# Filler matmuls on the tensor engine around the first group's x transposes during setup

A Trainium2 kernel in raw Bass, reviewed for correctness before it was run.

## The reference

~~~python
import numpy as np
import jax
import jax.numpy as jnp
def _softmax(x, axis=-1):
    return jax.nn.softmax(x, axis=axis)
def _gelu(x):
    return jax.nn.gelu(x, approximate=True)
def _silu(x):
    return jax.nn.silu(x)
def _sigmoid(x):
    return jax.nn.sigmoid(x)
def _layernorm(x, axis=-1, eps=1e-05):
    m = jnp.mean(x, axis=axis, keepdims=True)
    v = jnp.var(x, axis=axis, keepdims=True)
    return (x - m) / jnp.sqrt(v + eps)
def _scatter_add(tgt, idx, src, axis=0):
    return tgt.at[idx].add(src)
def _segment_sum(src, seg, n):
    return jax.ops.segment_sum(src, seg, n)
kernel_name = 'mk_prb_d1_jaxref_r8_35386a'
def setup_inputs(seed: int=0):
    np.random.seed(seed)
    _w = jnp.asarray
    def _L0_attn_setup():
        import jax, jax.numpy as jnp
        import numpy as np
        B, T, V = (4, 512, 128)
        NB = 64
        C = 32
        key = jax.random.key(seed)
        ks = jax.random.split(key, 8)
        return {'x': jax.random.normal(ks[0], (B, T, V), dtype=jnp.float32), 'basis': jax.random.normal(ks[1], (V, 2 * NB), dtype=jnp.float32), 'q_coeffs': jax.random.normal(ks[2], (C, 2 * NB), dtype=jnp.float32) * 0.02, 'k_coeffs': jax.random.normal(ks[3], (C, 2 * NB), dtype=jnp.float32) * 0.02, 'v_coeffs': jax.random.normal(ks[4], (C, 2 * NB), dtype=jnp.float32) * 0.02, 'o_coeffs': jax.random.normal(ks[5], (C, 2 * NB), dtype=jnp.float32) * 0.02, 'decay_logit': jnp.float32(3.0), 'out_scale': jnp.float32(0.1)}
    _L0_attn_in = _L0_attn_setup()
    def _L0_ffn_setup():
        import jax, jax.numpy as jnp
        import numpy as np
        B, S, H, I, E, K = (4, 256, 128, 512, 4, 2)
        def _layer_norm(h, g, b, eps=1e-05):
            mu = h.mean(-1, keepdims=True)
            var = ((h - mu) ** 2).mean(-1, keepdims=True)
            return (h - mu) * jax.lax.rsqrt(var + eps) * g + b
        key = jax.random.key(seed)
        ks = jax.random.split(key, 24)
        rn = lambda k, shape, s=0.02: jax.random.normal(k, shape, dtype=jnp.float32) * s
        z = lambda shape: jnp.zeros(shape, jnp.float32)
        o = lambda shape: jnp.ones(shape, jnp.float32)
        return {'x': rn(ks[0], (B, S, H), 1.0), 'router_w': rn(ks[1], (H, E)), 'router_b': z((E,)), 'load_balancer': o((E,)), 'sw_w1': rn(ks[2], (H, I)), 'sw_w3': rn(ks[3], (H, I)), 'sw_w2': rn(ks[4], (I, H)), 'me_eq_w': rn(ks[5], (H, H)), 'me_eq_b': z((H,)), 'me_wv': rn(ks[6], (H, H)), 'me_bv': z((H,)), 'me_wo': rn(ks[7], (H, H)), 'me_bo': z((H,)), 'me_c1w': rn(ks[8], (H, 2 * H)), 'me_c1b': z((2 * H,)), 'me_c2w': rn(ks[9], (2 * H, H)), 'me_c2b': z((H,)), 'ce_syn_w': rn(ks[10], (H, H)), 'ce_syn_b': z((H,)), 'ce_wv': rn(ks[11], (H, H)), 'ce_bv': z((H,)), 'ce_wo': rn(ks[12], (H, H)), 'ce_bo': z((H,)), 'ce_n1g': o((H,)), 'ce_n1b': z((H,)), 'ce_f1w': rn(ks[13], (H, 2 * H)), 'ce_f1b': z((2 * H,)), 'ce_f2w': rn(ks[14], (2 * H, H)), 'ce_f2b': z((H,)), 'ce_n2g': o((H,)), 'ce_n2b': z((H,)), 'ce_gen_w': rn(ks[15], (H, H)), 'ce_gen_b': z((H,)), 'ml_w1': rn(ks[16], (H, I)), 'ml_b1': z((I,)), 'ml_w2': rn(ks[17], (I, H)), 'ml_b2': z((H,))}
    _L0_ffn_in = _L0_ffn_setup()
    _d = {'L0_attn_x': _L0_attn_in['x'], 'L0_attn_basis': _L0_attn_in['basis'], 'L0_attn_q_coeffs': _L0_attn_in['q_coeffs'], 'L0_attn_k_coeffs': _L0_attn_in['k_coeffs'], 'L0_attn_v_coeffs': _L0_attn_in['v_coeffs'], 'L0_attn_o_coeffs': _L0_attn_in['o_coeffs'], 'L0_attn_decay_logit': _L0_attn_in['decay_logit'], 'L0_attn_out_scale': _L0_attn_in['out_scale'], 'L0_ffn_router_w': _L0_ffn_in['router_w'], 'L0_ffn_router_b': _L0_ffn_in['router_b'], 'L0_ffn_load_balancer': _L0_ffn_in['load_balancer'], 'L0_ffn_sw_w1': _L0_ffn_in['sw_w1'], 'L0_ffn_sw_w3': _L0_ffn_in['sw_w3'], 'L0_ffn_sw_w2': _L0_ffn_in['sw_w2'], 'L0_ffn_me_eq_w': _L0_ffn_in['me_eq_w'], 'L0_ffn_me_eq_b': _L0_ffn_in['me_eq_b'], 'L0_ffn_me_wv': _L0_ffn_in['me_wv'], 'L0_ffn_me_bv': _L0_ffn_in['me_bv'], 'L0_ffn_me_wo': _L0_ffn_in['me_wo'], 'L0_ffn_me_bo': _L0_ffn_in['me_bo'], 'L0_ffn_me_c1w': _L0_ffn_in['me_c1w'], 'L0_ffn_me_c1b': _L0_ffn_in['me_c1b'], 'L0_ffn_me_c2w': _L0_ffn_in['me_c2w'], 'L0_ffn_me_c2b': _L0_ffn_in['me_c2b'], 'L0_ffn_ce_syn_w': _L0_ffn_in['ce_syn_w'], 'L0_ffn_ce_syn_b': _L0_ffn_in['ce_syn_b'], 'L0_ffn_ce_wv': _L0_ffn_in['ce_wv'], 'L0_ffn_ce_bv': _L0_ffn_in['ce_bv'], 'L0_ffn_ce_wo': _L0_ffn_in['ce_wo'], 'L0_ffn_ce_bo': _L0_ffn_in['ce_bo'], 'L0_ffn_ce_n1g': _L0_ffn_in['ce_n1g'], 'L0_ffn_ce_n1b': _L0_ffn_in['ce_n1b'], 'L0_ffn_ce_f1w': _L0_ffn_in['ce_f1w'], 'L0_ffn_ce_f1b': _L0_ffn_in['ce_f1b'], 'L0_ffn_ce_f2w': _L0_ffn_in['ce_f2w'], 'L0_ffn_ce_f2b': _L0_ffn_in['ce_f2b'], 'L0_ffn_ce_n2g': _L0_ffn_in['ce_n2g'], 'L0_ffn_ce_n2b': _L0_ffn_in['ce_n2b'], 'L0_ffn_ce_gen_w': _L0_ffn_in['ce_gen_w'], 'L0_ffn_ce_gen_b': _L0_ffn_in['ce_gen_b'], 'L0_ffn_ml_w1': _L0_ffn_in['ml_w1'], 'L0_ffn_ml_b1': _L0_ffn_in['ml_b1'], 'L0_ffn_ml_w2': _L0_ffn_in['ml_w2'], 'L0_ffn_ml_b2': _L0_ffn_in['ml_b2']}
    _x0 = _d['L0_attn_x']
    _d['L0_attn_x'] = jax.random.normal(jax.random.fold_in(jax.random.key(seed), 1), (16, 512, 128), dtype=_x0.dtype)
    del _x0
    return _d
def reference(L0_attn_x, L0_attn_basis, L0_attn_q_coeffs, L0_attn_k_coeffs, L0_attn_v_coeffs, L0_attn_o_coeffs, L0_attn_decay_logit, L0_attn_out_scale, L0_ffn_router_w, L0_ffn_router_b, L0_ffn_load_balancer, L0_ffn_sw_w1, L0_ffn_sw_w3, L0_ffn_sw_w2, L0_ffn_me_eq_w, L0_ffn_me_eq_b, L0_ffn_me_wv, L0_ffn_me_bv, L0_ffn_me_wo, L0_ffn_me_bo, L0_ffn_me_c1w, L0_ffn_me_c1b, L0_ffn_me_c2w, L0_ffn_me_c2b, L0_ffn_ce_syn_w, L0_ffn_ce_syn_b, L0_ffn_ce_wv, L0_ffn_ce_bv, L0_ffn_ce_wo, L0_ffn_ce_bo, L0_ffn_ce_n1g, L0_ffn_ce_n1b, L0_ffn_ce_f1w, L0_ffn_ce_f1b, L0_ffn_ce_f2w, L0_ffn_ce_f2b, L0_ffn_ce_n2g, L0_ffn_ce_n2b, L0_ffn_ce_gen_w, L0_ffn_ce_gen_b, L0_ffn_ml_w1, L0_ffn_ml_b1, L0_ffn_ml_w2, L0_ffn_ml_b2):
    def _L0_attn_ref(x, basis, q_coeffs, k_coeffs, v_coeffs, o_coeffs, decay_logit, out_scale):
        import jax, jax.numpy as jnp
        import numpy as np
        B, T, V = (4, 512, 128)
        NB = 64
        C = 32
        q_w = basis @ q_coeffs.T
        k_w = basis @ k_coeffs.T
        v_w = basis @ v_coeffs.T
        o_w = basis @ o_coeffs.T
        queries = x @ q_w
        keys = x @ k_w
        values = x @ v_w
        scores = jnp.einsum('btc,bsc->bts', queries, keys)
        decay = jax.nn.sigmoid(decay_logit)
        t = x.shape[1]
        pos = jnp.arange(t)
        diff = pos[None, :] - pos[:, None]
        causal = (diff > 0).astype(x.dtype)
        decay_weights = decay ** jnp.maximum(diff - 1, 0).astype(x.dtype) * causal
        scores = scores * decay_weights[None]
        retrieved = jnp.einsum('bts,bsc->btc', scores, values)
        return retrieved @ o_w.T * out_scale
    def _L0_ffn_ref(x, router_w, router_b, load_balancer, sw_w1, sw_w3, sw_w2, me_eq_w, me_eq_b, me_wv, me_bv, me_wo, me_bo, me_c1w, me_c1b, me_c2w, me_c2b, ce_syn_w, ce_syn_b, ce_wv, ce_bv, ce_wo, ce_bo, ce_n1g, ce_n1b, ce_f1w, ce_f1b, ce_f2w, ce_f2b, ce_n2g, ce_n2b, ce_gen_w, ce_gen_b, ml_w1, ml_b1, ml_w2, ml_b2):
        import jax, jax.numpy as jnp
        import numpy as np
        B, S, H, I, E, K = (4, 256, 128, 512, 4, 2)
        def _layer_norm(h, g, b, eps=1e-05):
            mu = h.mean(-1, keepdims=True)
            var = ((h - mu) ** 2).mean(-1, keepdims=True)
            return (h - mu) * jax.lax.rsqrt(var + eps) * g + b
        logits = jnp.einsum('bsh,he->bse', x, router_w) + router_b + load_balancer
        rw, sel = jax.lax.top_k(logits, K)
        rw = jax.nn.softmax(rw, axis=-1)
        e0 = jax.nn.silu(x @ sw_w1) * (x @ sw_w3) @ sw_w2
        eq = x @ me_eq_w + me_eq_b
        sym = (eq @ me_wv + me_bv) @ me_wo + me_bo
        e1 = jax.nn.gelu(sym @ me_c1w + me_c1b, approximate=False) @ me_c2w + me_c2b
        syn = x @ ce_syn_w + ce_syn_b
        attn = (syn @ ce_wv + ce_bv) @ ce_wo + ce_bo
        h2 = _layer_norm(syn + attn, ce_n1g, ce_n1b)
        ff = jax.nn.relu(h2 @ ce_f1w + ce_f1b) @ ce_f2w + ce_f2b
        h2 = _layer_norm(h2 + ff, ce_n2g, ce_n2b)
        e2 = h2 @ ce_gen_w + ce_gen_b
        e3 = jax.nn.gelu(x @ ml_w1 + ml_b1, approximate=False) @ ml_w2 + ml_b2
        stack = jnp.stack([e0, e1, e2, e3], axis=2)
        gathered = jnp.take_along_axis(stack, sel[..., None], axis=2)
        return (rw[..., None] * gathered).sum(axis=2)
    x = L0_attn_x
    xn = _layernorm(x, axis=-1)
    x = x + _L0_attn_ref(xn, L0_attn_basis, L0_attn_q_coeffs, L0_attn_k_coeffs, L0_attn_v_coeffs, L0_attn_o_coeffs, L0_attn_decay_logit, L0_attn_out_scale) + _L0_ffn_ref(xn, L0_ffn_router_w, L0_ffn_router_b, L0_ffn_load_balancer, L0_ffn_sw_w1, L0_ffn_sw_w3, L0_ffn_sw_w2, L0_ffn_me_eq_w, L0_ffn_me_eq_b, L0_ffn_me_wv, L0_ffn_me_bv, L0_ffn_me_wo, L0_ffn_me_bo, L0_ffn_me_c1w, L0_ffn_me_c1b, L0_ffn_me_c2w, L0_ffn_me_c2b, L0_ffn_ce_syn_w, L0_ffn_ce_syn_b, L0_ffn_ce_wv, L0_ffn_ce_bv, L0_ffn_ce_wo, L0_ffn_ce_bo, L0_ffn_ce_n1g, L0_ffn_ce_n1b, L0_ffn_ce_f1w, L0_ffn_ce_f1b, L0_ffn_ce_f2w, L0_ffn_ce_f2b, L0_ffn_ce_n2g, L0_ffn_ce_n2b, L0_ffn_ce_gen_w, L0_ffn_ce_gen_b, L0_ffn_ml_w1, L0_ffn_ml_b1, L0_ffn_ml_w2, L0_ffn_ml_b2)
    return x
_drawn_inputs = setup_inputs
def setup_inputs(seed=0):
    import zlib
    import numpy as np
    out = dict(_drawn_inputs(seed))
    spreads = {'L0_ffn_router_b': (0.0, 0.8),
     'L0_ffn_load_balancer': (1.0, 0.6),
     'L0_ffn_me_eq_b': (0.0, 0.8),
     'L0_ffn_me_bv': (0.0, 0.8),
     'L0_ffn_me_bo': (0.0, 2.0),
     'L0_ffn_me_c1b': (0.0, 2.0),
     'L0_ffn_me_c2b': (0.0, 2.0),
     'L0_ffn_ce_syn_b': (0.0, 2.0),
     'L0_ffn_ce_bv': (0.0, 2.0),
     'L0_ffn_ce_bo': (0.0, 2.0),
     'L0_ffn_ce_n1g': (1.0, 0.6),
     'L0_ffn_ce_n1b': (0.0, 2.0),
     'L0_ffn_ce_f1b': (0.0, 2.0),
     'L0_ffn_ce_f2b': (0.0, 2.0),
     'L0_ffn_ce_n2g': (1.0, 0.6),
     'L0_ffn_ce_n2b': (0.0, 2.0),
     'L0_ffn_ce_gen_b': (0.0, 2.0),
     'L0_ffn_ml_b1': (0.0, 2.0),
     'L0_ffn_ml_b2': (0.0, 2.0)}
    factors = {'L0_ffn_router_w': 8.0,
     'L0_ffn_sw_w1': 8.0,
     'L0_ffn_sw_w3': 8.0,
     'L0_ffn_sw_w2': 8.0,
     'L0_ffn_me_eq_w': 8.0,
     'L0_ffn_me_wv': 8.0,
     'L0_ffn_me_wo': 8.0,
     'L0_ffn_me_c1w': 8.0,
     'L0_ffn_me_c2w': 8.0,
     'L0_ffn_ce_syn_w': 49.815,
     'L0_ffn_ce_wv': 47.562,
     'L0_ffn_ce_wo': 46.484,
     'L0_ffn_ce_f1w': 45.824,
     'L0_ffn_ce_f2w': 34.381,
     'L0_ffn_ce_gen_w': 26.579,
     'L0_ffn_ml_w1': 8.0,
     'L0_ffn_ml_w2': 8.0}
    for name, (base, spread) in spreads.items():
        noise = np.random.default_rng([zlib.crc32(name.encode()), seed]).standard_normal(out[name].shape)
        drawn = base * np.exp(spread * noise) if base else spread * noise
        out[name] = jnp.asarray(drawn.astype(out[name].dtype))
    for name, factor in factors.items():
        out[name] = (out[name] * factor).astype(out[name].dtype)
    return out
~~~

## The kernel before

This version passed the check below.

Parts that the change does not touch are left out, as marked.

~~~python
from contextlib import ExitStack
import concourse.bass as bass
from concourse import mybir
F32 = mybir.dt.float32
F32R = mybir.dt.float32r
I32 = mybir.dt.int32
ALU = mybir.AluOpType
ACT = mybir.ActivationFunctionType
AX = mybir.AxisListType
P = 128
GROUPS = 16
T = 512
NT = T // P
PAIRS = GROUPS // 2
C = 32
E = 4
I = 512
EPS = 1e-5
DMA_INC = 16
LOADS = [
    [("ce_x0", P + 1), ("ce_wv", P), ("ce_wo", P)],
    [("basisT", P), ("qkT", 4 * C), ("vcT", C), ("ocT", C), ("router", E)],
# ... lines 23 to 27 left out
COL, LOAD_OF, SPAN = {}, {}, []
# ... lines 29 to 36 left out
WCOLS = _at
VECS = ["me_bv", "me_bo", "me_c1b0", "me_c1b1", "ce_bv", "ce_bo", "n1g", "n1b", "f1b0", "f1b1", "f2b",
        "n2g", "n2b", "ml_b10", "ml_b11", "ml_b12", "ml_b13", "ml_b2"]
ROWS = {"gen_b": (0, P), "router_b": (P, E), "balancer": (P + E, E), "decay_logit": (P + 2 * E, 1),
        "out_scale": (P + 2 * E + 1, 1), "me_c2b": (P + 2 * E + 2, P)}
RCOLS = 2 * (P + E + 1)
# ... lines 43 to 46 left out
SCOLS = _at
WEIGHT_SPLITS = [(SPLIT["w1"], "sw_w1", 2 * I), (SPLIT["ml"], "ml_w1", I + 2 * P), (SPLIT["f2"], "f2w", 2 * P)]
FIRST_SPLITS = 2
EX_BANK = {3: 0, 0: 1, 2: 1, 1: 0}
TOKW = 2 * P + E
ZEROTH = T - 2
DIAGONALS = T + P - 1
UNITS = ([f"tok{t}" for t in range(NT)] + ["a0", "b0", "c0", "c1", "c2", "c3"]
         + [f"sc{t}" for t in range(NT)] + ["a1", "b1", "f1_0", "f1_1", "a2", "b2", "a3", "b3", "f2", "m0", "m1", "ut"])
NU = len(UNITS)
BANKS = 4
assert 2 * NU % BANKS == 0
class Group:
    def __init__(self, pair, off):
        self.pair, self.off = pair, off
        self.par = off % 2
    def next(self):
        return Group(self.pair, self.off + 1)
    def prev(self):
        return Group(self.pair, self.off - 1)
    def count(self, per, n):
        return self.pair * (2 * per) + (self.off * per + n)
# ... lines 69 to 81 left out
def build(nc: bass.Bass, x: bass.AP, weights: bass.AP, vecs: bass.AP, rows: bass.AP, out: bass.AP):
    with ExitStack() as ctx:
        def sb(name, shape, dt=F32):
            return ctx.enter_context(nc.sbuf_tensor(name, shape, dt))
        def sem(name):
            return ctx.enter_context(nc.semaphore(name))
        W = sb("W", [P, WCOLS])
        VEC = sb("VEC", [P, len(VECS)])
        ROW = sb("ROW", [P, RCOLS])
        WH = sb("WH", [P, SCOLS], F32R)
        WL = sb("WL", [P, SCOLS], F32R)
        TH = sb("TH", [P, TOKW], F32R)
        TL = sb("TL", [P, TOKW], F32R)
        tokb = sb("tokb", [P, P + E])
        ident = sb("ident", [P, P])
        center = sb("center", [P, P])
        me_b = sb("me_b", [P, 2])
# ... lines 99 to 112 left out
        X = [sb(f"X{k}", [P, NT, P]) for k in range(2)]
        OUT = [sb(f"OUT{k}", [P, NT, P]) for k in range(2)]
# ... lines 115 to 120 left out
        Q = sb("Q", [3 * C, T], F32R)
        K = sb("K", [3 * C, T], F32R)
# ... lines 123 to 153 left out
        S = [ctx.enter_context(nc.psum_tensor(f"S{b}", [P, T], F32)) for b in range(BANKS)]
        TR = ctx.enter_context(nc.psum_tensor("TR", [P, T], F32))
        EX = [ctx.enter_context(nc.psum_tensor(f"EX{b}", [P, NT, P], F32)) for b in range(2)]
        ATT = ctx.enter_context(nc.psum_tensor("ATT", [P, NT, P], F32))
# ... lines 158 to 217 left out
        ALL = [S[0], S[1], S[2], S[3], EX[0], EX[1], ATT]
        flat = [b[:, :] if len(b.shape) == 2 else b[:, :, :].rearrange("p t n -> p (t n)") for b in ALL]
        FIRST = ["ce1", "vT", "oT", "qk", "ce", "ce_b", "vo"]
        MM = FIRST + ["me1", "gen", "me2", "gen_b", "ml_b", "me", "me_b"]
        TAKEN = [name for name in MM if name not in ("ce1", "vT", "oT")]
        SETUP_EX = {"me1": 1, "gen": 0, "me2": 1, "gen_b": 0, "ml_b": 0, "me": 1, "me_b": 1}
        bank_of = [n % len(ALL) if n < len(FIRST) else ALL.index(EX[SETUP_EX[MM[n]]]) for n in range(len(MM))]
        def prod(name, rows_=P, cols=P):
            if name == "me_b":
                return flat[bank_of[MM.index("me")]][:, 2 * P:2 * P + 2]
            return flat[bank_of[MM.index(name)]][0:rows_, 0:cols]
        block = ctx.enter_context(nc.Block())
        def turns(eng, turn, tail):
            turn(Group(0, 0), True, False)
            turn(Group(0, 1), False, False)
            with eng.Fori(1, PAIRS - 1) as i:
                turn(Group(i, 0), False, False)
                turn(Group(i, 1), False, False)
            turn(Group(PAIRS - 1, 0), False, False)
            turn(Group(PAIRS - 1, 1), False, True)
            tail(Group(PAIRS - 1, 1))
        @block.sync
        def _(sp):
            def load_x(g):
                sp.dma_start(X[g.par][:, :, :], x[g.index()].rearrange("(t p) h -> p t h", p=P)) \
                    .then_inc(x_loaded[g.par], DMA_INC)
            load_x(Group(0, 0))
            for n, (a, b) in enumerate(SPAN):
                sp.dma_start(W[:, a:b], weights[:, a:b]).then_inc(w_loaded[n], DMA_INC)
            load_x(Group(0, 1))
            for name in ("gen_b", "me_c2b"):
                at, width = ROWS[name]
# ... lines 250 to 259 left out
            def turn(g, first, last):
                if not first:
                    store(g.prev())
                if two_more(g):
                    sp.wait_ge(att_added, g.count(1, 1))
                    load_x(Group(g.pair, g.off + 2))
            turns(sp, turn, store)
            for k in range(2):
                sp.wait_ge(out_stored[k], DMA_INC * PAIRS)
        @block.gpsimd
        def _(pool):
# ... lines 271 to 279 left out
            const(pool.memset(b2_rows[:, :].bitcast(F32), 0.0))
            const(pool.memset(ident[:, :], 0.0))
            const(pool.affine_select(out=ident[:, :], in_=ident[:, :], compare_op=ALU.not_equal, fill=1.0, base=0,
                                     pattern=[[-1, P]], channel_multiplier=1))
            const(pool.tensor_scalar(center[:, :], ident[:, :], 1.0, -1.0 / P, ALU.mult, ALU.add))
            const(pool.memset(earlier[:, :, :], 0.0))
            for e in range(1, E):
# ... lines 287 to 296 left out
            def norm_x(g):
                pool.wait_ge(x_stats, g.count(1, 1))
                norm("x", X[g.par], xn, x_normed)
            norm_x(Group(0, 0))
            def low_weights(splits):
                for n in splits:
                    first_col, name, width = WEIGHT_SPLITS[n]
                    pool.wait_ge(split_high, n + 1)
                    src = w(name, 0, width)
                    cols = slice(first_col, first_col + width)
                    pool.tensor_tensor(WL[:, cols], src, WH[:, cols], ALU.subtract).then_inc(split_low, 1)
            low_weights(range(FIRST_SPLITS))
            def turn(g, first, last):
# ... lines 310 to 320 left out
                if two_more(g):
                    norm_x(Group(g.pair, g.off + 2))
            def root_u(g):
                pool.wait_ge(u_stats, g.count(1, 1))
# ... lines 325 to 329 left out
        def _(act):
# ... lines 331 to 349 left out
            act.copy(ce_x1[:, :], prod("ce1")).then_inc(ce_linked, 1)
            act.activation(bcast[:, 0, :], prod("ce1", cols=P + 1)[:, P:P + 1].broadcast_to([P, P]), ACT.Identity,
                           bias=vec("ce_bv")).then_inc(ce_linked, 1)
            act.wait_ge(setup_mm, MM.index("vT") + 1)
# ... lines 354 to 357 left out
            act.wait_ge(setup_mm, MM.index("ce") + 1)
            act.copy(WH[:, SPLIT["qk"]:SPLIT["qk"] + 4 * C], prod("qk", cols=4 * C)).then_inc(fold_high, 1)
            act.copy(TH[:, P:2 * P], prod("ce")).then_inc(fold_high, 1)
            act.wait_ge(setup_mm, MM.index("vo") + 1)
            act.copy(TH[:, 0:P], prod("vo")).then_inc(fold_high, 1)
            high_weights(0)
            take_x(Group(0, 0))
            high_weights(1)
            act.wait_ge(w_loaded[LOAD_OF["gen_w"]], DMA_INC)
# ... lines 367 to 414 left out
        def _(dve):
# ... lines 416 to 444 left out
            assert step[0] == DECAY_STEPS
            x_moments(Group(0, 0))
            taken = [0]
            def product(name):
# ... lines 449 to 457 left out
            dve.wait_ge(fold_high, 1)
            took(dve.tensor_tensor(WL[:, qk], prod("qk", cols=4 * C), WH[:, qk], ALU.subtract))
            product("ce")
            dve.wait_ge(fold_high, 2)
# ... lines 462 to 469 left out
            def x_low(g):
                dve.wait_ge(x_high, g.count(1, 1))
                dve.tensor_tensor(xl[g.par][:, :], TR[:, :], xh[g.par][:, :], ALU.subtract).then_inc(x_split, 1)
            x_low(Group(0, 0))
            dve.wait_ge(vec_loaded, DMA_INC)
            def fold_first():
                dve.wait_ge(w_loaded[LOAD_OF["me_x0"]], DMA_INC)
                product("me1")
                dve.tensor_scalar(me_x1[:, P:P + 1], prod("me1", cols=P + 1)[:, P:P + 1], vec("me_bv"), None, ALU.add)
                took(dve.tensor_copy(me_x1[:, 0:P], prod("me1")))
                product("gen")
                took(dve.tensor_copy(gen_c[:, :], prod("gen")))
            def fold_second():
                product("me2")
                dve.tensor_scalar(me_x2[:, P:P + 1], prod("me2", cols=P + 1)[:, P:P + 1], vec("me_bo"), None, ALU.add)
                took(dve.tensor_copy(me_x2[:, 0:P], prod("me2")))
                product("gen_b")
# ... lines 487 to 492 left out
                    dst = b2_rows[at:at + 1, :].rearrange("p (t n) -> p t n", t=NT)
                    high = b2_high[at:at + 1, :].unsqueeze(1).broadcast_to([1, NT, P])
                    full = prod("ml_b")[at:at + 1, :].unsqueeze(1).broadcast_to([1, NT, P])
                    if what == "high":
                        dve.tensor_copy(dst, high)
                    else:
                        took(dve.tensor_tensor(dst, full, high, ALU.subtract))
            def fold_last():
                me = slice(SPLIT["me"], SPLIT["me"] + 2 * P)
                product("me")
                dve.wait_ge(setup_mm, len(MM))
                link(dve.tensor_copy(WH[:, me], prod("me", cols=2 * P)))
                took(dve.tensor_tensor(WL[:, me], prod("me", cols=2 * P), WH[:, me], ALU.subtract))
                product("me_b")
                took(dve.tensor_tensor(me_b[:, :], prod("me_b", cols=2),
                                       VEC[:, VECS.index("me_c1b0"):VECS.index("me_c1b0") + 2], ALU.add))
            def mix(g, n, e):
                dve.wait_ge(ex_ready, g.count(E, n))
                for t in range(NT):
                    ins = dve.scalar_tensor_tensor(out=OUT[g.par][:, t, :], in0=EX[EX_BANK[e]][:, t, :],
                                                   scalar=coef[g.par][:, t, e:e + 1], in1=OUT[g.par][:, t, :],
                                                   op0=ALU.mult, op1=ALU.add)
                ins.then_inc(ex_taken, 1)
            def expert2_scale(g):
                dve.wait_ge(u_rstd, g.count(1, 1))
                dve.wait_ge(ex_ready, g.count(E, 4))
                for t in range(NT):
                    ins = dve.scalar_tensor_tensor(out=e2[:, t, :], in0=EX[EX_BANK[2]][:, t, :],
                                                   scalar=rstd["u"][:, t:t + 1], in1=gen_bias[:, :],
                                                   op0=ALU.mult, op1=ALU.add)
                ins.then_inc(ex_taken, 1)
            def expert1(g):
                dve.wait_ge(ex_taken, g.count(E, 2))
                mix(g, 3, 1)
            def expert2_add(g):
                dve.wait_ge(ex_taken, g.count(E, 4))
                for t in range(NT):
                    ins = dve.scalar_tensor_tensor(out=OUT[g.par][:, t, :], in0=e2[:, t, :],
                                                   scalar=coef[g.par][:, t, 2:3], in1=OUT[g.par][:, t, :],
                                                   op0=ALU.mult, op1=ALU.add)
                ins.then_inc(out_ready, 1)
            def u_moments(g):
                dve.wait_ge(unit_ready, g.count(NU, NU))
                for t in range(NT):
                    ins = dve.bn_stats(stats["u"][:, t, :], S[g.bank("ut")][:, t * P:(t + 1) * P])
                ins.then_inc(released[g.bank("ut")], 1)
            def u_combine(g):
                dve.drain()
                for t in range(NT):
                    ins = dve.bn_aggr(mv["u"][:, t, :], stats["u"][:, t, :])
                ins.then_inc(u_stats, 1)
            def expert0(g):
                dve.wait_ge(ex_taken, g.count(E, 1))
                mix(g, 2, 0)
            def turn(g, first, last):
                def unit(name):
                    dve.wait_ge(unit_ready, g.count(NU, UNITS.index(name) + 1))
                    return S[g.bank(name)], released[g.bank(name)]
                if not first:
                    u_moments(g.prev())
                for t in range(NT):
                    dve.wait_ge(z_taken, g.count(NT, t + 1))
                    dve.tensor_tensor(pl[:, t, :], S[g.bank(f"tok{t}")][:, P:TOKW], tokb[:, :], ALU.add) \
                        .then_inc(released[g.bank(f"tok{t}")], 1)
                for t in range(NT):
                    b = g.bank(f"tok{t}")
                    dve.wait_ge(released[b], g.uses_before(f"tok{t}") + 1)
                    dve.bn_stats(stats["c"][:, t, :], pl[:, t, 0:P])
                dve.drain()
                for t in range(NT):
                    ins = dve.bn_aggr(mv["c"][:, t, :], stats["c"][:, t, :])
                ins.then_inc(c_stats, 1)
                def masked_scores():
                    for s in range(NT):
                        n = (s + 1) * P
                        sc, free = unit(f"sc{s}")
                        dve.tensor_tensor(pr[:, s, 0:n], sc[:, 0:n], mask[:, T - n:T], ALU.mult).then_inc(free, 1)
                def silu(j):
                    dve.wait_ge(th_ready, g.count(4, j + 1))
                    a, a_free = S[g.bank(f"a{j}")], released[g.bank(f"a{j}")]
                    dve.scalar_tensor_tensor(out=gate[:, j, :], in0=th[:, j, :], scalar=1.0, in1=a[:, :],
                                             op0=ALU.add, op1=ALU.mult).then_inc(a_free, 1)
                    b, b_free = unit(f"b{j}")
                    dve.wait_ge(a_free, g.uses_before(f"a{j}") + 1)
                    dve.tensor_tensor(hid[0][:, j, :], gate[:, j, :], b[:, :], ALU.mult).then_inc(b_free, 1)
                dve.wait_ge(qk_high, g.count(2, 1))
                dve.tensor_tensor(Q[C:2 * C, :], qk_bank[C:2 * C, :], Q[C:2 * C, :], ALU.subtract)
                silu(0)
                dve.wait_ge(qk_high, g.count(2, 2))
                dve.tensor_tensor(K[2 * C:3 * C, :], qk_bank[3 * C:4 * C, :], K[C:2 * C, :], ALU.subtract) \
                    .then_inc(qk_split, 1)
                if first:
                    x_moments(g.next())
                    dve.wait_ge(mask_loaded, DMA_INC)
                masked_scores()
                if first:
                    fold_first()
                if not first:
                    expert0(g.prev())
                    u_combine(g.prev())
                dve.wait_ge(h2_high, g.count(1, 1))
                dve.tensor_tensor(h2l[:, :], h2[:, :], h2h[:, :], ALU.subtract).then_inc(h2_low, 1)
                silu(1)
                if first:
                    fold_second()
                rs = [0]
                def route(ins):
                    rs[0] += 1
                    ins.then_inc(route_step, 1)
                    dve.wait_ge(route_step, g.count(ROUTE_STEPS, rs[0]))
                logit = pl[:, :, P:P + E]
                mine = logit.unsqueeze(3).broadcast_to([P, NT, E, E])
                other = logit.unsqueeze(2).broadcast_to([P, NT, E, E])
                route(dve.tensor_tensor(same[:, :, :, :], other, mine, ALU.is_equal))
                route(dve.tensor_tensor(same[:, :, :, :], same[:, :, :, :],
                                        earlier[:, :, :].unsqueeze(1).broadcast_to([P, NT, E, E]), ALU.mult))
                route(dve.tensor_tensor(more[:, :, :, :], other, mine, ALU.is_gt))
                route(dve.tensor_tensor(more[:, :, :, :], more[:, :, :, :], same[:, :, :, :], ALU.add))
                route(dve.tensor_reduce(rank[:, :, :], more[:, :, :, :], AX.X, ALU.add))
                route(dve.scalar_tensor_tensor(out=top[:, :, :], in0=rank[:, :, :], scalar=1.5, in1=logit,
                                               op0=ALU.is_lt, op1=ALU.mult))
                route(dve.tensor_reduce(topsum[:, :], top[:, :, :], AX.X, ALU.add))
                dve.scalar_tensor_tensor(out=lean[:, :, :], in0=topsum[:, :].unsqueeze(2).broadcast_to([P, NT, E]),
                                         scalar=-0.5, in1=logit, op0=ALU.mult, op1=ALU.add).then_inc(lean_ready, 1)
                route(dve.tensor_scalar(half[:, :, :], rank[:, :, :], 1.5, 0.5, ALU.is_lt, ALU.mult))
                if first:
                    fold_bias3()
                else:
                    expert1(g.prev())
                    expert2_scale(g.prev())
                wait(dve, out_stored[g.par], g.half(DMA_INC, 0))
                dve.wait_ge(att_ready, g.count(1, 1))
                dve.tensor_tensor(OUT[g.par][:, :, :], ATT[:, :, :], X[g.par][:, :, :], ALU.add) \
                    .then_inc(att_added, 1)
                silu(2)
                dve.wait_ge(tlean_ready, g.count(1, 1))
                route(dve.scalar_tensor_tensor(out=coef[g.par][:, :, :], in0=tlean[:, :, :], scalar=1.0,
                                               in1=half[:, :, :], op0=ALU.add, op1=ALU.mult))
                assert rs[0] == ROUTE_STEPS
                silu(3)
                if first:
                    fold_last()
                else:
                    expert2_add(g.prev())
                f2, free = unit("f2")
                dve.scalar_tensor_tensor(out=u[:, :], in0=f2[:, :], scalar=vec("f2b"), in1=h2[:, :],
                                         op0=ALU.add, op1=ALU.add).then_inc(free, 1)
                dve.wait_ge(att_added, g.count(1, 1))
                for t in range(NT):
                    ins = dve.scalar_tensor_tensor(out=OUT[g.par][:, t, :], in0=row("me_c2b"),
                                                   scalar=coef[g.par][:, t, 1:2], in1=OUT[g.par][:, t, :],
                                                   op0=ALU.mult, op1=ALU.add)
                ins.then_inc(bias1_added, 1)
                if not last:
                    x_low(g.next())
                dve.wait_ge(bias1_added, g.count(1, 1))
                mix(g, 1, 3)
                if two_more(g):
                    x_moments(Group(g.pair, g.off + 2))
            def tail(g):
                u_moments(g)
                u_combine(g)
                expert0(g)
                expert1(g)
                expert2_scale(g)
                expert2_add(g)
            turns(dve, turn, tail)
        @block.tensor
        def _(pe):
            done = [0]
            def setup(name, n_out, lhsT, rhs=None, rows_=P):
                assert MM[done[0]] == name
                before = [n for n in range(done[0]) if bank_of[n] == bank_of[done[0]]]
                if before:
                    after(MM[before[-1]])
                pairs = ((lhsT, rhs),) if rhs is not None else lhsT
                for n, (a, b) in enumerate(pairs):
                    ins = pe.matmul(prod(name, rows_, n_out), a, b, start=(n == 0), stop=(n == len(pairs) - 1))
                ins.then_inc(setup_mm, 1)
                done[0] += 1
            def after(name):
                pe.wait_ge(setup_took, TAKEN.index(name) + 1)
            pe.wait_ge(w_loaded[LOAD_OF["ce_x0"]], DMA_INC)
            setup("ce1", P + 1, w("ce_wv"), w("ce_x0"))
            pe.wait_ge(w_loaded[LOAD_OF["basisT"]], DMA_INC)
            setup("vT", P, w("vcT"), w("basisT"), C)
            setup("oT", P, w("ocT"), w("basisT"), C)
            setup("qk", 4 * C, w("basisT"), w("qkT"))
            pe.wait_ge(pool_const, POOL_CONSTS)
            pe.wait_ge(ce_linked, 2)
            setup("ce", P, ((ce_x1[:, :], w("ce_wo")), (w("ce_x0", 0, P), ident[:, :])))
            pe.wait_ge(ce_linked, 3)
            setup("ce_b", P, ((bcast[:, 0, :], w("ce_wo")), (bcast[:, 3, :], ident[:, :])))
            pe.wait_ge(setup_act, 2)
            setup("vo", P, vT[:, :], oT[:, :])
            def turn_x(g):
                for t in range(NT):
                    pe.wait_ge(x_normed, g.count(NT, t + 1))
                    ins = pe.transpose(TR[:, t * P:(t + 1) * P], xn[:, t, :], ident[:, :])
                ins.then_inc(x_turned, 1)
            turn_x(Group(0, 0))
            def fold_first():
                pe.wait_ge(w_loaded[LOAD_OF["me_x0"]], DMA_INC)
                setup("me1", P + 1, w("me_wv"), w("me_x0"))
                pe.wait_ge(setup_act, ACT_SETUP)
                setup("gen", P, center[:, :], gen_s[:, :])
            def fold_second():
                after("me1")
                setup("me2", P + 1, w("me_wo"), me_x1[:, :])
                setup("gen_b", P, bcast[:, 1, :], w("gen_w"))
            def fold_bias3():
                after("gen_b")
                setup("ml_b", P, bcast[:, 2, :], ident[:, :])
            def fold_last():
                after("me2")
                setup("me", 2 * P, me_x2[:, 0:P], w("me_c1w"))
                for j in range(2):
                    ins = pe.matmul(prod("me_b")[:, j:j + 1], w("me_c1w", j * P, P),
                                    me_x2[:, P:P + 1], start=True, stop=True)
                ins.then_inc(setup_mm, 1)
            after("vo")
            def project(g, e, unit, weight):
                b = g.bank(unit)
                pe.wait_ge(released[b], g.uses_before(unit) + 1)
                if e == 3:
                    pe.matmul(EX[EX_BANK[3]][:, :, :].rearrange("p t n -> p (t n)"), ones[:, :], b2_rows[:, :],
                              start=True, stop=False)
                for t in range(NT):
                    for j in range(4):
                        ins = pe.matmul(EX[EX_BANK[e]][:, t, :], hid[e][:, j, t * P:(t + 1) * P],
                                        weight[:, j * P:(j + 1) * P], start=(e == 0 and j == 0),
                                        stop=(j == 3 and (e == 0 or t == NT - 1)))
                ins.then_inc(ex_ready, 1)
            def expert1(g):
                pe.wait_ge(ex_taken, g.count(E, 1))
                b = g.bank("m1")
                pe.wait_ge(released[b], g.uses_before("m1") + 1)
                for t in range(NT):
                    for j in range(2):
                        ins = pe.matmul(EX[EX_BANK[1]][:, t, :], hid[1][:, j, t * P:(t + 1) * P],
                                        w("me_c2w", j * P, P), start=(j == 0), stop=(j == 1))
                ins.then_inc(ex_ready, 1)
            def expert2(g):
                pe.wait_ge(ex_taken, g.count(E, 2))
                for t in range(NT):
                    ins = pe.matmul(EX[EX_BANK[2]][:, t, :], u[:, t * P:(t + 1) * P], gen_c[:, :],
                                    start=True, stop=True)
                ins.then_inc(ex_ready, 1)
            def turn(g, first, last):
                def fill(name):
                    wait(pe, released[g.bank(name)], g.uses_before(name))
                    return S[g.bank(name)]
                def three(name, col, hi, lo):
                    bank = fill(name)
                    wh, wl = WH[:, col:col + P], WL[:, col:col + P]
                    pe.matmul(bank[:, :], wh, hi, start=True, stop=False)
                    pe.matmul(bank[:, :], wh, lo, start=False, stop=False)
                    pe.matmul(bank[:, :], wl, hi, start=False, stop=True).then_inc(unit_ready, 1)
                h, l = xh[g.par][:, :], xl[g.par][:, :]
                pe.wait_ge(x_split, g.count(1, 1))
                for t in range(NT):
                    bank = fill(f"tok{t}")
                    pe.matmul(bank[:, 0:TOKW], h[:, t * P:(t + 1) * P], TH[:, :], start=True, stop=False)
                    pe.matmul(bank[:, 0:TOKW], h[:, t * P:(t + 1) * P], TL[:, :], start=False, stop=False)
                    pe.matmul(bank[:, 0:TOKW], l[:, t * P:(t + 1) * P], TH[:, :], start=False, stop=True) \
                        .then_inc(unit_ready, 1)
                wait(pe, att_added, g.count(1, 0))
                wh, wl = (m[:, SPLIT["qk"]:SPLIT["qk"] + 4 * C] for m in (WH, WL))
                pe.matmul(qk_bank, wh, h, start=True, stop=False)
                pe.matmul(qk_bank, wh, l, start=False, stop=False)
                pe.matmul(qk_bank, wl, h, start=False, stop=True).then_inc(qk_ready, 1)
                def gates(j):
                    three(f"a{j}", SPLIT["w1"] + j * P, h, l)
                    three(f"b{j}", SPLIT["w3"] + j * P, h, l)
                if first:
                    fold_first()
                    pe.wait_ge(split_low, 1)
                gates(0)
                if first:
                    pe.wait_ge(split_low, 2)
                for j in range(4):
                    three(f"c{j}", SPLIT["ml"] + j * P, h, l)
                pe.wait_ge(qk_split, g.count(1, 1))
                for s in range(NT):
                    if s == NT - 1:
                        for t in range(NT):
                            pe.wait_ge(c_normed, g.count(NT, t + 1))
                            ins = pe.transpose(TR[:, t * P:(t + 1) * P], n1[:, t, :], ident[:, :])
                        ins.then_inc(c_turned, 1)
                    bank = fill(f"sc{s}")
                    pe.matmul(bank[:, 0:(s + 1) * P], K[:, s * P:(s + 1) * P], Q[:, 0:(s + 1) * P],
                              start=True, stop=True).then_inc(unit_ready, 1)
                gates(1)
                if first:
                    fold_second()
                else:
                    expert1(g.prev())
                    expert2(g.prev())
                pe.wait_ge(h2_low, g.count(1, 1))
                three("f1_0", SPLIT["f1"], h2h[:, :], h2l[:, :])
                three("f1_1", SPLIT["f1"] + P, h2h[:, :], h2l[:, :])
                if first:
                    fold_bias3()
                b = g.bank(f"sc{NT - 1}")
                pe.wait_ge(released[b], g.uses_before(f"sc{NT - 1}") + 1)
                for t in range(NT):
                    for s in range(t, NT):
                        ins = pe.matmul(ATT[:, t, :], pr[:, s, t * P:(t + 1) * P], z[:, s, :],
                                        start=(s == t), stop=(s == NT - 1))
                ins.then_inc(att_ready, 1)
                if first:
                    fold_last()
                gates(2)
                gates(3)
                if first:
                    after("ml_b")
                    pe.wait_ge(split_low, len(WEIGHT_SPLITS))
                    pe.wait_ge(half_done, 1)
                    pe.wait_ge(w_loaded[LOAD_OF["ml_w2"]], DMA_INC)
                else:
                    pe.wait_ge(ex_taken, g.prev().count(E, 3))
                project(g, 3, "c3", w("ml_w2"))
                bank = fill("f2")
                for j in range(2):
                    pe.wait_ge(hid_low, g.count(2, j + 1))
                    wh, wl = (m[:, SPLIT["f2"] + j * P:SPLIT["f2"] + (j + 1) * P] for m in (WH, WL))
                    pe.matmul(bank[:, :], wh, hidh[:, j, :], start=(j == 0), stop=False)
                    pe.matmul(bank[:, :], wh, hidl[:, j, :], start=False, stop=False)
                    ins = pe.matmul(bank[:, :], wl, hidh[:, j, :], start=False, stop=(j == 1))
                ins.then_inc(unit_ready, 1)
                pe.wait_ge(h2_ready, g.count(1, 1))
                if not last:
                    turn_x(g.next())
                if first:
                    pe.wait_ge(setup_took, len(TAKEN))
                else:
                    pe.wait_ge(ex_taken, g.prev().count(E, 4))
                project(g, 0, "b3", scaled)
                three("m0", SPLIT["me"], h, l)
                three("m1", SPLIT["me"] + P, h, l)
                b = g.bank("f2")
                pe.wait_ge(released[b], g.uses_before("f2") + 1)
                bank = fill("ut")
                for t in range(NT):
                    ins = pe.transpose(bank[:, t * P:(t + 1) * P], u[:, t * P:(t + 1) * P], ident[:, :])
                ins.then_inc(unit_ready, 1)
            def tail(g):
                expert1(g)
                expert2(g)
            turns(pe, turn, tail)
ROUTE_STEPS = 9
DECAY_STEPS = 10
POOL_CONSTS = 12
ACT_SETUP = 6
def kernel(**inputs):
    import numpy as np
    import concourse.bacc as bacc
    from concourse.bass_utils import run_bass_kernel_spmd
    a = {k[7:] if k.startswith("L0_ffn_") else k: np.asarray(v) for k, v in inputs.items()}
    def chunks(m):
        return np.concatenate([m[j * P:(j + 1) * P] for j in range(m.shape[0] // P)], axis=1)
    basis_t = a["L0_attn_basis"].T
    q, k = a["L0_attn_q_coeffs"].T, a["L0_attn_k_coeffs"].T
    packed = {
        "basisT": basis_t, "qkT": np.concatenate([q, q, k, k], axis=1),
        "vcT": a["L0_attn_v_coeffs"].T, "ocT": a["L0_attn_o_coeffs"].T,
        "ce_x0": np.concatenate([a["ce_syn_w"].T, a["ce_syn_b"][:, None]], axis=1),
        "ce_wv": a["ce_wv"], "ce_wo": a["ce_wo"], "router": a["router_w"], "gen_w": a["ce_gen_w"],
        "sw_w1": a["sw_w1"], "sw_w3": a["sw_w3"],
        "me_x0": np.concatenate([a["me_eq_w"].T, a["me_eq_b"][:, None]], axis=1),
        "me_wv": a["me_wv"], "me_wo": a["me_wo"], "me_c1w": a["me_c1w"],
        "ml_w1": a["ml_w1"], "f1w": a["ce_f1w"],
        "f2w": chunks(a["ce_f2w"]), "sw_w2": chunks(a["sw_w2"]), "me_c2w": chunks(a["me_c2w"]),
        "ml_w2": chunks(a["ml_w2"]),
    }
    weights = np.concatenate([packed[name] for load in LOADS for name, _ in load], axis=1)
    c1b, f1b, mlb = (a[n].reshape(-1, P) for n in ("me_c1b", "ce_f1b", "ml_b1"))
    vecs = {"me_bv": a["me_bv"], "me_bo": a["me_bo"], "me_c1b0": c1b[0], "me_c1b1": c1b[1],
            "ce_bv": a["ce_bv"], "ce_bo": a["ce_bo"], "n1g": a["ce_n1g"], "n1b": a["ce_n1b"],
            "f1b0": f1b[0], "f1b1": f1b[1], "f2b": a["ce_f2b"], "n2g": a["ce_n2g"], "n2b": a["ce_n2b"],
            "ml_b10": mlb[0], "ml_b11": mlb[1], "ml_b12": mlb[2], "ml_b13": mlb[3],
            "ml_b2": a["ml_b2"]}
    row = np.concatenate([a["ce_gen_b"], a["router_b"], a["load_balancer"],
                          a["L0_attn_decay_logit"].reshape(1), a["L0_attn_out_scale"].reshape(1),
                          a["me_c2b"]])
    arrays = {
        "x": np.ascontiguousarray(a["L0_attn_x"]),
        "weights": np.ascontiguousarray(weights),
        "vecs": np.ascontiguousarray(np.stack([vecs[n] for n in VECS], axis=1)),
        "rows": np.ascontiguousarray(row[None, :]),
    }
    nc = bacc.Bacc("TRN2", target_bir_lowering=False, num_devices=1)
    args = [nc.dram_tensor(n, v.shape, mybir.dt.from_np(v.dtype), kind="ExternalInput").ap()
            for n, v in arrays.items()]
    out = nc.dram_tensor("out", (GROUPS, T, P), F32, kind="ExternalOutput").ap()
    build(nc, *args, out)
    r = run_bass_kernel_spmd(nc, [arrays], core_ids=[0])
    return r.results[0]["out"]
~~~

## The change

The change keeps the tensor engine busy while it would otherwise wait for the first normalised x tiles, so that its clock is already released when the main stream of matmuls starts. Small fp32 products of `ident` with the first columns of `W` are issued before, between and after the four transposes of `turn_x(Group(0, 0))`. Their results go to a PSUM bank that is free at that point and are never read. Later calls of `turn_x` keep `between=0` and are unchanged.

~~~diff
--- before.py
+++ after.py
@@ -684,14 +684,21 @@
             pe.wait_ge(ce_linked, 3)
             setup("ce_b", P, ((bcast[:, 0, :], w("ce_wo")), (bcast[:, 3, :], ident[:, :])))
             pe.wait_ge(setup_act, 2)
             setup("vo", P, vT[:, :], oT[:, :])
-            def turn_x(g):
+            def idle_products(count, cols):
+                for _ in range(count):
+                    pe.matmul(S[1][:, 0:cols], ident[:, :], W[:, 0:cols], start=True, stop=True)
+            def turn_x(g, between=0):
                 for t in range(NT):
                     pe.wait_ge(x_normed, g.count(NT, t + 1))
                     ins = pe.transpose(TR[:, t * P:(t + 1) * P], xn[:, t, :], ident[:, :])
+                    if t < NT - 1:
+                        idle_products(between, P // 2)
                 ins.then_inc(x_turned, 1)
-            turn_x(Group(0, 0))
+            idle_products(IDLE_BEFORE, P // 2)
+            turn_x(Group(0, 0), IDLE_BETWEEN)
+            idle_products(IDLE_BEHIND, P)
             def fold_first():
                 pe.wait_ge(w_loaded[LOAD_OF["me_x0"]], DMA_INC)
                 setup("me1", P + 1, w("me_wv"), w("me_x0"))
                 pe.wait_ge(setup_act, ACT_SETUP)
@@ -841,8 +848,11 @@
                 expert2(g)
             turns(pe, turn, tail)
 ROUTE_STEPS = 9
 DECAY_STEPS = 10
+IDLE_BEFORE = 2
+IDLE_BETWEEN = 1
+IDLE_BEHIND = 4
 POOL_CONSTS = 12
 ACT_SETUP = 6
 def kernel(**inputs):
     import numpy as np
~~~

## The check

The check is the build for the chip, then a run in the instruction-level simulator with its race detector on. The run must end, and the outputs must be finite and agree with the reference within bounds. The ways it can end:

A. it passes
B. a data race: two accesses to the same memory (SBUF, PSUM or DRAM) that nothing orders, a PSUM bank conflict among them
C. a semaphore race: a wait that different increments can meet, or an increment or clear that is not ordered with a wait and can change what the wait sees
D. deadlock or hang: instructions wait on each other for ever, whether the build finds the cycle, the simulator stops, or the run times out
E. NaN or inf turns up in an output or on the way
F. wrong values: finite, but they differ from the reference by more than the check allows
G. a read of memory that was never written or still holds another tile's data, or an access out of bounds
H. the build refuses the kernel: no space, an operand or instruction that the hardware rules do not allow, or a check of the builder such as low-precision accumulation
I. the chip stops the program with an error

## The review, before the run

The change adds only PE instructions, with no new wait and no new increment. What can break is the bank they write, the operands they read, and the increment that `turn_x` attaches to `ins`.

**Bank S[1], earlier contents.** `FIRST` places setup products with `n % len(ALL)`: ce1 in S[0], vT in S[1], oT in S[2], qk in S[3], ce in EX[0], ce_b in EX[1], vo in ATT. The filler therefore overwrites the vT product. Its reader is ACT, which waits for `MM.index("vT") + 1` and evacuates the bank into SBUF `vT`. PE passes `pe.wait_ge(setup_act, 2)` before `setup("vo", P, vT[:, :], oT[:, :])`, which reads those SBUF copies. The instruction that writes `vT` is the one that reads S[1], so the wait that made `vo` legal also closes this write-after-read. The copy itself is in omitted lines, but the earlier version could not have passed without that order. `TAKEN` leaves out vT, so DVE is not a second reader.

**Bank S[1], later contents.** The first main-loop unit in S[1] is written by PE after the filler in program order. It opens with `start=True`, so the stale filler data and written-bits do not matter. Its readers wait, directly or through another engine's wait, on `unit_ready`, incremented by that unit's last matmul. Earlier PE writes are covered by PE order, as the first two matmuls of `three` already are. Every filler is `start=True, stop=True`, so no accumulation group stays open.

**Bank conflict.** While the filler runs, DVE and ACT may be reading S[3] (qk), EX[0], EX[1], ATT or TR. No engine but PE touches S[1] then. The eight banks are S0–S3, TR, EX0, EX1 and ATT. `qk_bank` is guarded by `att_added`, which points to ATT and away from S[1].

**Operand W[:, 0:cols].** At most 128 columns are read. `ce_x0` is the first entry of the first load, 129 columns wide. PE already waited on `w_loaded[LOAD_OF["ce_x0"]]`, so nothing unwritten is read. Later loads fill other column spans. No shown line writes `W` after its load.

**Operand ident.** Pool writes it, and `pe.wait_ge(pool_const, POOL_CONSTS)` comes earlier on PE. It is not rewritten.

**Increment on `ins`.** `idle_products` keeps its matmul results to itself and never rebinds `ins`. After the loop `ins` is still the t = 3 transpose. `x_turned` rises once per group, after all four transposes, as before.

**Loop trips.** Only the setup call passes `IDLE_BETWEEN`. Calls inside `turn`, including those in `Fori`, use `between=0`, giving `range(0)`. The total is 2 + 3·1 + 4 = 9 filler matmuls, once.

**Deadlock.** A filler has no wait and nothing waits for one. It only delays PE slightly. `x_normed` is still awaited in order.

**Shapes, dtypes, names.** The stationary operand is [128,128] fp32, the moving operand [128,64] or [128,128] fp32, and the output [128,64] or [128,128] fp32 within one 2 KiB bank. An existing product, `(w("ce_x0", 0, P), ident[:, :])`, uses the same tensors. The `IDLE_*` constants are module globals defined before `build` is called.

**Numerics.** The filler multiplies finite weights by the identity and nothing reads the result. TR is untouched, so the outputs should be unchanged.

The least trusted place is the choice of S[1] right after the vT product, because its safety rests on `setup_act >= 2` covering ACT's PSUM read in lines not shown. The dependence of `vo` on the same copies closes it.

Chances: A 95%, B 2%, C 0.5%, D 0.5%, E 0.3%, F 0.5%, G 0.5%, H 0.5%, I 0.2%.

Forecast: A

## The result

The version passed the check. It also gave the right result on a Trainium2 chip.

## An earlier try

An earlier version of this change failed with a data race:

~~~text
PsumBankConflict: PSUM bank conflict (core 0): DVE READ(EX1) and the earlier PE WRITE(EX1) both use PSUM bank 6, partitions 0-31, and nothing orders them: the earlier instruction is PE instruction #13 and engine DVE is only synchronized with PE instructions through #8. Two engines may not access one 2048-byte PSUM bank within the same 32-partition quadrant at the same time, reads included and whether or not their bytes overlap (here partitions 0-127 on PE and 0-127 on DVE): the bank is one single-ported RAM per partition and the hardware does not arbitrate. On trn2 the NEFF runs to completion and NRT reports TRAINIUM_NC_ERROR_TYPE_PSUM_COLLISION (NRT_EXEC_COMPLETED_WITH_ERR, code 1004), a colliding read can return corrupted data and a colliding Activation or DVE write is mostly dropped; measured for every pairing of a PE write, an Activation read or write and a DVE read or write in one block, clean across quadrants and across banks. Order the two with a semaphore wait, or put them on different banks. (neuron-cc's scheduler fences such pairs, in a pass concourse does not run; Tile serializes the accesses to each PSUM bank.)
[cut]
~~~

From that version to this one:

~~~diff
--- before.py
+++ after.py
@@ -679,31 +679,31 @@
             setup("oT", P, w("ocT"), w("basisT"), C)
             setup("qk", 4 * C, w("basisT"), w("qkT"))
             pe.wait_ge(pool_const, POOL_CONSTS)
             pe.wait_ge(ce_linked, 2)
             setup("ce", P, ((ce_x1[:, :], w("ce_wo")), (w("ce_x0", 0, P), ident[:, :])))
             pe.wait_ge(ce_linked, 3)
             setup("ce_b", P, ((bcast[:, 0, :], w("ce_wo")), (bcast[:, 3, :], ident[:, :])))
             pe.wait_ge(setup_act, 2)
             setup("vo", P, vT[:, :], oT[:, :])
-            def idle_products(count):
+            def idle_products(count, cols):
                 for _ in range(count):
-                    pe.matmul(EX[1][:, 0, :], ident[:, :], W[:, 0:P], start=True, stop=True)
+                    pe.matmul(S[1][:, 0:cols], ident[:, :], W[:, 0:cols], start=True, stop=True)
             def turn_x(g, between=0):
                 for t in range(NT):
                     pe.wait_ge(x_normed, g.count(NT, t + 1))
                     ins = pe.transpose(TR[:, t * P:(t + 1) * P], xn[:, t, :], ident[:, :])
                     if t < NT - 1:
-                        idle_products(between)
+                        idle_products(between, P // 2)
                 ins.then_inc(x_turned, 1)
-            idle_products(IDLE_BEFORE)
+            idle_products(IDLE_BEFORE, P // 2)
             turn_x(Group(0, 0), IDLE_BETWEEN)
-            idle_products(IDLE_BEHIND)
+            idle_products(IDLE_BEHIND, P)
             def fold_first():
                 pe.wait_ge(w_loaded[LOAD_OF["me_x0"]], DMA_INC)
                 setup("me1", P + 1, w("me_wv"), w("me_x0"))
                 pe.wait_ge(setup_act, ACT_SETUP)
                 setup("gen", P, center[:, :], gen_s[:, :])
             def fold_second():
                 after("me1")
                 setup("me2", P + 1, w("me_wo"), me_x1[:, :])
                 setup("gen_b", P, bcast[:, 1, :], w("gen_w"))
@@ -843,19 +843,19 @@
                 for t in range(NT):
                     ins = pe.transpose(bank[:, t * P:(t + 1) * P], u[:, t * P:(t + 1) * P], ident[:, :])
                 ins.then_inc(unit_ready, 1)
             def tail(g):
                 expert1(g)
                 expert2(g)
             turns(pe, turn, tail)
 ROUTE_STEPS = 9
 DECAY_STEPS = 10
-IDLE_BEFORE = 4
+IDLE_BEFORE = 2
 IDLE_BETWEEN = 1
 IDLE_BEHIND = 4
 POOL_CONSTS = 12
 ACT_SETUP = 6
 def kernel(**inputs):
     import numpy as np
     import concourse.bacc as bacc
     from concourse.bass_utils import run_bass_kernel_spmd
     a = {k[7:] if k.startswith("L0_ffn_") else k: np.asarray(v) for k, v in inputs.items()}
~~~

## Which parts matter

Each of these was run through the same check:

- the change without its part at lines 692 to 693 (from `ins.then_inc(x_turned, 1)`) of the kernel before: passed the check

## Why

The filler is safe because of the bank it writes and where it stands. Setup products take banks by `n % len(ALL)`, so ce1, vT, oT, qk, ce, ce_b and vo sit in `S[0]`, `S[1]`, `S[2]`, `S[3]`, `EX[0]`, `EX[1]` and `ATT`. A filler must go to a bank whose last reader PE has already waited for.

**S[1] before the filler.** It holds the vT product, which ACT copies to the SBUF tensor `vT`. PE waits at `pe.wait_ge(setup_act, 2)`, because `setup("vo", P, vT[:, :], oT[:, :])` reads those copies. The fillers follow that line, so the same wait orders the PSUM read before them. The copies stand in lines left out, but `vo` could not be right without that order. Moving the first filler above that wait would give up the order that the wait provides (not run).

**EX[1] in the earlier try.** The earlier version wrote `EX[1][:, 0, :]`, which held ce_b. `TAKEN` lists ce_b, so DVE reads it. The first wait shown on PE that covers that read is on `setup_took`: `after("vo")` asks for count 4, and count 3 would do for ce_b. All the fillers come before `after("vo")`, and they call `pe.matmul` directly instead of `setup`, whose `after(MM[before[-1]])` guards a reused bank.

The tool reports exactly that pair: "DVE READ(EX1) and the earlier PE WRITE(EX1)", with DVE "only synchronized with PE instructions through #8". Counting PE matmuls from one, ce1, vT, oT and qk are 1–4, ce is 5–6, ce_b is 7–8, vo is 9 and the four leading fillers are 10–13. The message fits #8 as the end of ce_b and #13 as the last leading filler, if the tool counts that way. A late DVE read could also have returned filler data in place of ce_b. By the same reasoning `S[3]` would have been unsafe, since DVE reads qk there and PE has not waited for it (not run).

**S[1] after the filler.** Its next use is a main-loop unit written by PE with `start=True`, so filler data and written-bits do not survive in the columns it writes. Readers wait on `unit_ready`, raised by that unit's last matmul, or, as DVE does for the tok units, on another engine's semaphore (`z_taken`), whose own wait stands in lines left out. PE matmuls finish in program order, so this covers the fillers too.

**Operands.** `W[:, 0:cols]` reads at most 128 columns of `ce_x0`, which is 129 wide and already awaited. `ident` is covered by `pe.wait_ge(pool_const, POOL_CONSTS)`.

**The increment.** `idle_products` never assigns `ins`, so `ins.then_inc(x_turned, 1)` stays on the fourth transpose. An `ins =` inside the loop's body would matter only if a filler then came last; the test `t < NT - 1` prevents that as well.

**Later groups.** Other calls of `turn_x` use `between=0`, so `Fori` trips gain nothing. There are 2 + 3 + 4 = 9 fillers, once.

The run without the part at lines 692 to 693 calls `turn_x(Group(0, 0))` as before, so no filler is issued. Its pass therefore says little beyond the pass of the kernel before.

Between the failing try and this version the bank, the widths and `IDLE_BEFORE` all changed. No run separates them, though of the three the message names only the bank. Whether the fillers save time is not shown.

## On a chip

This version gave the right result on a Trainium2 chip, so correctness is not left open for the run made. A simulator pass does not show whether the fillers release the PE clock: the Trainium skill's TensorE page says the clock follows a free-running activity window of about 3.4 µs whose phase varies from run to run, and no timing is shown.

## The review in hindsight

The forecast was right. The deciding step was assigning each setup product to its bank and then asking which wait on PE covers the reader of vT: "the wait that made `vo` legal also closes this write-after-read." That holds although the copy itself is in lines left out.

The review also noted that DVE and ACT may still be reading `S[3]`, `EX[0]`, `EX[1]`, `ATT` or `TR` while the filler runs. The earlier try failed on one of these, `EX[1]`, so the distinction it drew between `S[1]` and the others is the one that the evidence supports. It put its least trust in the choice of bank, which is the place where the earlier try had gone wrong.

It did not point out that the fillers bypass the bank guard inside `setup` and precede `after("vo")`, which is why so much rests on the choice of bank and on the waits already passed. That is an omission, not an error.

## What to carry to other kernels

When dummy matmuls are added to keep the tensor engine busy, treat their output as a real write: list what the PSUM bank last held, who reads it, and which wait already passed on PE covers that reader. A result that nobody reads can still conflict with another engine reading the same bank, as the earlier try on `EX[1]` showed. If the kernel has a helper that guards reuse of a bank, check by hand any matmul that goes around it.
